# Rebalancing of the scatter chains' start, the pacing of the accumulator clearing, and the point at which edge loading waits for the stored node products

A Trainium2 kernel in raw Bass, reviewed for correctness before it was run.

## The reference

~~~python
import numpy as np
import jax
import jax.numpy as jnp
def _softmax(x, axis=-1):
    return jax.nn.softmax(x, axis=axis)
def _gelu(x):
    return jax.nn.gelu(x, approximate=True)
def _silu(x):
    return jax.nn.silu(x)
def _sigmoid(x):
    return jax.nn.sigmoid(x)
def _layernorm(x, axis=-1, eps=1e-05):
    m = jnp.mean(x, axis=axis, keepdims=True)
    v = jnp.var(x, axis=axis, keepdims=True)
    return (x - m) / jnp.sqrt(v + eps)
def _scatter_add(tgt, idx, src, axis=0):
    return tgt.at[idx].add(src)
def _segment_sum(src, seg, n):
    return jax.ops.segment_sum(src, seg, n)
kernel_name = 'mk_gnn_resnorm_d1_gnn_r8_01353a'
def setup_inputs(seed: int=0):
    np.random.seed(seed)
    _w = jnp.asarray
    def _rec_inputs():
        import jax
        import jax.numpy as jnp
        _gk = jax.random.key(seed)
        x = -0.000202 + 1 * jax.random.normal(jax.random.fold_in(_gk, 1), (12500, 128), jnp.float32)
        _s = jax.random.randint(jax.random.fold_in(_gk, 2), (100000,), 0, 12500, jnp.int32)
        _d = jax.random.randint(jax.random.fold_in(_gk, 3), (100000,), 0, 12500, jnp.int32)
        _loop = jnp.arange(12500, dtype=jnp.int32)
        src = jnp.concatenate([_s, _d, _loop])
        dst = jnp.concatenate([_d, _s, _loop])
        _o = jnp.argsort(dst, stable=True)
        src = src[_o]
        dst = dst[_o]
        edge_attr3_1x20 = jax.random.uniform(jax.random.fold_in(_gk, 11), (212500, 1, 20), jnp.float32, 0.0, 1)
        edge_weight1 = jax.random.uniform(jax.random.fold_in(_gk, 13), (212500, 1), jnp.float32, 0.0, 0.999999)
        return (x, src, dst, edge_attr3_1x20, edge_weight1)
    x, src, dst, edge_attr3_1x20, edge_weight1 = _rec_inputs()
    def _L0_gnn_setup():
        import jax, jax.numpy as jnp
        import numpy as np
        N_ATOMS = 6250
        N_PAIRS = 75000
        D_FEAT = 128
        D_FILT = 128
        N_RBF = 20
        def ssp(x):
            return jax.nn.softplus(x) - jnp.log(2.0).astype(x.dtype)
        key = jax.random.key(seed)
        ks = jax.random.split(key, 12)
        inp = {'x': jax.random.normal(ks[0], (N_ATOMS, D_FEAT), dtype=jnp.float32), 'pairlist': jax.random.randint(ks[1], (2, N_PAIRS), 0, N_ATOMS, dtype=jnp.int64), 'f_ij': jax.random.uniform(ks[2], (N_PAIRS, 1, N_RBF), dtype=jnp.float32), 'f_ij_cutoff': jax.random.uniform(ks[3], (N_PAIRS, 1), dtype=jnp.float32), 'W_in': jax.random.normal(ks[4], (D_FEAT, D_FILT), dtype=jnp.float32) * 0.05, 'W_f1': jax.random.normal(ks[5], (N_RBF, D_FILT), dtype=jnp.float32) * 0.05, 'b_f1': jnp.zeros((D_FILT,), dtype=jnp.float32), 'W_f2': jax.random.normal(ks[6], (D_FILT, D_FILT), dtype=jnp.float32) * 0.05, 'b_f2': jnp.zeros((D_FILT,), dtype=jnp.float32), 'W_o1': jax.random.normal(ks[7], (D_FILT, D_FEAT), dtype=jnp.float32) * 0.05, 'b_o1': jnp.zeros((D_FEAT,), dtype=jnp.float32), 'W_o2': jax.random.normal(ks[8], (D_FEAT, D_FEAT), dtype=jnp.float32) * 0.05, 'b_o2': jnp.zeros((D_FEAT,), dtype=jnp.float32)}
        return inp
    _L0_gnn_all = _L0_gnn_setup()
    _L0_gnn_in = {k: v for k, v in _L0_gnn_all.items() if k in ('W_in', 'W_f1', 'b_f1', 'W_f2', 'b_f2', 'W_o1', 'b_o1', 'W_o2', 'b_o2')}
    del _L0_gnn_all
    return {'x': x, 'src': src, 'dst': dst, 'edge_attr3_1x20': edge_attr3_1x20, 'edge_weight1': edge_weight1, 'L0_gnn_W_in': _L0_gnn_in['W_in'], 'L0_gnn_W_f1': _L0_gnn_in['W_f1'], 'L0_gnn_b_f1': _L0_gnn_in['b_f1'], 'L0_gnn_W_f2': _L0_gnn_in['W_f2'], 'L0_gnn_b_f2': _L0_gnn_in['b_f2'], 'L0_gnn_W_o1': _L0_gnn_in['W_o1'], 'L0_gnn_b_o1': _L0_gnn_in['b_o1'], 'L0_gnn_W_o2': _L0_gnn_in['W_o2'], 'L0_gnn_b_o2': _L0_gnn_in['b_o2']}
def reference(x, src, dst, edge_attr3_1x20, edge_weight1, L0_gnn_W_in, L0_gnn_W_f1, L0_gnn_b_f1, L0_gnn_W_f2, L0_gnn_b_f2, L0_gnn_W_o1, L0_gnn_b_o1, L0_gnn_W_o2, L0_gnn_b_o2):
    import jax
    import jax.numpy as jnp
    def _L0_gnn_ref(x, pairlist, f_ij, f_ij_cutoff, W_in, W_f1, b_f1, W_f2, b_f2, W_o1, b_o1, W_o2, b_o2):
        import jax, jax.numpy as jnp
        import numpy as np
        N_ATOMS = 6250
        N_PAIRS = 75000
        D_FEAT = 128
        D_FILT = 128
        N_RBF = 20
        def ssp(x):
            return jax.nn.softplus(x) - jnp.log(2.0).astype(x.dtype)
        n_atoms = x.shape[0]
        h = x @ W_in
        Wij = ssp(f_ij[:, 0, :] @ W_f1 + b_f1) @ W_f2 + b_f2
        idx_i = pairlist[0]
        idx_j = pairlist[1]
        x_ij = h[idx_j] * Wij * f_ij_cutoff
        agg = jax.ops.segment_sum(x_ij, idx_i, num_segments=n_atoms)
        out = ssp(agg @ W_o1 + b_o1) @ W_o2 + b_o2
        return out
    edge_index = jnp.stack([src, dst])
    x = _layernorm(x + _L0_gnn_ref(x, edge_index, edge_attr3_1x20, edge_weight1, L0_gnn_W_in, L0_gnn_W_f1, L0_gnn_b_f1, L0_gnn_W_f2, L0_gnn_b_f2, L0_gnn_W_o1, L0_gnn_b_o1, L0_gnn_W_o2, L0_gnn_b_o2), axis=-1)
    return x
_drawn_inputs = setup_inputs
def setup_inputs(seed=0):
    import zlib
    import numpy as np
    out = dict(_drawn_inputs(seed))
    spreads = {'L0_gnn_b_f1': (0.0, 0.8),
     'L0_gnn_b_f2': (0.0, 0.975),
     'L0_gnn_b_o1': (0.0, 2.0),
     'L0_gnn_b_o2': (0.0, 0.8)}
    factors = {'edge_attr3_1x20': 8.0, 'edge_weight1': 4.033, 'L0_gnn_W_f1': 6.949, 'L0_gnn_W_f2': 5.469}
    for name, (base, spread) in spreads.items():
        noise = np.random.default_rng([zlib.crc32(name.encode()), seed]).standard_normal(out[name].shape)
        drawn = base * np.exp(spread * noise) if base else spread * noise
        out[name] = jnp.asarray(drawn.astype(out[name].dtype))
    for name, factor in factors.items():
        out[name] = (out[name] * factor).astype(out[name].dtype)
    return out
~~~

## The kernel before

This version passed the check below.

Parts that the change does not touch are left out, as marked.

~~~python
import numpy as np
import concourse.bass as bass
from concourse import mybir
from contextlib import ExitStack
P = 128
ATOMS, FEAT, EDGES, RBF = 12500, 128, 212500, 20
TILES_PER_GROUP = 4
GROUP = TILES_PER_GROUP * P
SECTION = 2 * GROUP
SECTIONS = -(-EDGES // SECTION)
GROUPS = 2 * SECTIONS
TILES = GROUPS * TILES_PER_GROUP
EDGE_ROWS = SECTIONS * SECTION
BATCH = 4 * P
BATCHES = -(-ATOMS // BATCH)
ROWS = BATCHES * BATCH
SPARE = ROWS - 2 * P
CHAINS = 4
FIRST_CHAINS, FIRST_GROUPS = 2, 8
UNROLL = 6
SECTION_SLOTS = 3
NODE_SLOTS = 4
CLEAR = 2
ZERO_ROWS = 20
PARTS = 3
MERGED_SLOTS = 3
EPS = 1e-5
assert SPARE >= ATOMS and SECTIONS % 2 == 0
assert UNROLL * TILES_PER_GROUP % CHAINS == 0 and UNROLL % (2 * SECTION_SLOTS) == 0 and UNROLL % MERGED_SLOTS == 0
def gnn_program(nc, x_rows, x_cols, src_row, dst_row, src_col, dst_col, cut_col, rbf_t,
                w_in, w_f1, b_f1, w_f2, b_f2, w_o1, b_o1, w_o2, b_o2, lane, eye, out):
    f32, bf16, i16, i32, u32 = (mybir.dt.float32, mybir.dt.bfloat16, mybir.dt.int16,
                                mybir.dt.int32, mybir.dt.uint32)
    ALU, ACT, AX = mybir.AluOpType, mybir.ActivationFunctionType, mybir.AxisListType
    ds = bass.ds
    ctx = ExitStack()
    with ctx:
        def sb(name, shape, dt):
            return ctx.enter_context(nc.sbuf_tensor(name, shape, dt))
        def sem(name):
            return ctx.enter_context(nc.semaphore(name))
        def sems(name, n):
            return [sem(f"{name}{k}") for k in range(n)]
        h_parts = nc.dram_tensor("h_parts", [ROWS, PARTS * FEAT], bf16).ap()
        src16 = nc.dram_tensor("src16", [SECTIONS, SECTION], i16).ap()
        dst16 = nc.dram_tensor("dst16", [SECTIONS, SECTION], i16).ap()
        base_dram = nc.dram_tensor("base_dram", [1, SECTIONS], f32).ap()
        span_dram = nc.dram_tensor("span_dram", [1, SECTIONS], f32).ap()
        accum = [nc.dram_tensor(f"accum{q}", [ROWS, FEAT], f32).ap() for q in range(CHAINS)]
        w_in_sb = sb("w_in_sb", [P, FEAT], f32)
        w_f1_sb = sb("w_f1_sb", [P, FEAT], f32)
        w_f2_sb = sb("w_f2_sb", [P, FEAT], f32)
        w_o1_sb = sb("w_o1_sb", [P, FEAT], f32)
        w_o2_sb = sb("w_o2_sb", [P, FEAT], f32)
        eye_sb = sb("eye_sb", [P, P], f32)
        eye16 = sb("eye16", [P, P], bf16)
        lane_sb = sb("lane_sb", [P, 4], f32)
        ones16 = sb("ones16", [P, GROUP], bf16)
        shared_a = sb("shared_a", [P, 3 * GROUP * 7 // 2], f32)
        bias_row = shared_a[0:1, 0:3 * GROUP]
        bias_rest = shared_a[0:1, 3 * GROUP:6 * GROUP]
        bias_part = shared_a[0:1, 6 * GROUP:].bitcast(bf16).rearrange("o (t e) -> o t e", t=PARTS)
        acc_part = shared_a[:, 0:2 * 2 * 4 * FEAT].rearrange("p (s n e) -> p s n e", s=2, n=2)
        bias3 = sb("bias3", [P, 3, GROUP], bf16)
        zero_rows = sb("zero_rows", [P, ZERO_ROWS, FEAT], f32)
        cut_sb = sb("cut_sb", [P, TILES], f32)
        src_raw = sb("src_raw", [P, TILES], i32)
        src_f = sb("src_f", [P, TILES], f32)
        spare_gap = sb("spare_gap", [P, TILES], f32)
        dst_idx = sb("dst_idx", [P, TILES], i32)
        base_lane = sb("base_lane", [P, SECTIONS], f32)
        base_reg = sb("base_reg", [1, SECTIONS], i32)
# ... lines 73 to 75 left out
        HALF = SECTIONS // 2
        shared_b = sb("shared_b", [P, NODE_SLOTS * CHAINS * 4 * FEAT], f32)
        row32 = shared_b[0:HALF, 0:4 * SECTION].bitcast(i32).rearrange("p (a e) -> p a e", a=2)
        row16 = shared_b[0:HALF, 4 * SECTION:6 * SECTION].bitcast(i16).rearrange("p (a e) -> p a e", a=2)
        acc_in = shared_b[:, :].rearrange("p (s q e) -> p s q e", s=NODE_SLOTS, q=CHAINS)
        base_f = sb("base_f", [HALF, 2], f32)
        top_f = sb("top_f", [HALF, 2], f32)
# ... lines 83 to 92 left out
        act1 = sb("act1", [P, 2, GROUP], f32)
        h_cut = sb("h_cut", [P, 2, TILES_PER_GROUP, FEAT], f32)
        msg = sb("msg", [P, 2, TILES_PER_GROUP, FEAT + 1], f32)
        merged = sb("merged", [P, MERGED_SLOTS, TILES_PER_GROUP, FEAT], f32)
        gap = sb("gap", [P, MERGED_SLOTS, TILES_PER_GROUP], f32)
        row_idx = sb("row_idx", [P, MERGED_SLOTS, TILES_PER_GROUP], i32)
        gath_idx = sb("gath_idx", [P, 2, TILES_PER_GROUP], i32)
        gath = sb("gath", [P, 2, TILES_PER_GROUP, PARTS * FEAT], bf16)
        x_in = sb("x_in", [P, NODE_SLOTS, BATCH], f32)
        h_out = sb("h_out", [P, NODE_SLOTS, 4, PARTS, FEAT], bf16)
# ... lines 103 to 111 left out
        ps_z = ctx.enter_context(nc.psum_tensor("ps_z", [P, 2, GROUP], f32))
        ps_w = ctx.enter_context(nc.psum_tensor("ps_w", [P, 2, GROUP], f32))
        ps_h = ctx.enter_context(nc.psum_tensor("ps_h", [P, 2, GROUP], f32))
        ps_m = ctx.enter_context(nc.psum_tensor("ps_m", [P, 2, GROUP], f32))
        ps_hx = [ps_z[:, 0, :], ps_z[:, 1, :], ps_w[:, 0, :], ps_w[:, 1, :]]
        M = FEAT + 1
        const_in, bias_in, bias_dve, bias_ready = sem("const_in"), sem("bias_in"), sem("bias_dve"), sem("bias_ready")
        col_in, row_in, dst_in, idx_dve = sem("col_in"), sem("row_in"), sem("dst_in"), sem("idx_dve")
        row_out, base_out, base_in, prep_done = sem("row_out"), sem("base_out"), sem("base_in"), sem("prep_done")
        zero_set, zeroed = sem("zero_set"), sems("zeroed", CHAINS)
        w_in_loaded, padded = sem("w_in_loaded"), sem("padded")
        x_loaded = sems("x_loaded", NODE_SLOTS)
        h_mm, h_hi, h_r1, h_mid, h_lo = (sem(n) for n in ("h_mm", "h_hi", "h_r1", "h_mid", "h_lo"))
        h_stored = sems("h_stored", NODE_SLOTS)
        rbf_loaded, src_loaded = sems("rbf_loaded", SECTION_SLOTS), sems("src_loaded", SECTION_SLOTS)
        dst_loaded, win_loaded = sems("dst_loaded", SECTION_SLOTS), sems("win_loaded", SECTION_SLOTS)
# ... lines 128 to 133 left out
        az_done, az2_done = sem("az_done"), sem("az2_done")
        added = sems("added", CHAINS)
        acc_loaded, res_loaded, out_stored = sems("acc_loaded", NODE_SLOTS), sems("res_loaded", NODE_SLOTS), sems("out_stored", NODE_SLOTS)
        (pair_sums, agg_done, aggt_mm, aggt_done, z2_done, ez2_done, y2_done, ssp2_done, o_done, res_done,
# ... lines 138 to 141 left out
        CONST_DMAS, COL_DMAS, PREP_STEPS = 7, 2, 11
# ... lines 143 to 150 left out
        FIRST_TILES = FIRST_GROUPS * TILES_PER_GROUP
        def chain(i, c, q):
            first = isinstance(i, int) and group(i, c) < FIRST_GROUPS
            return (c * TILES_PER_GROUP + q) % (FIRST_CHAINS if first else CHAINS)
        def chain_scatters(i, c, q):
            if isinstance(i, int) and group(i, c) < FIRST_GROUPS:
                return (group(i, c) * TILES_PER_GROUP + q) // FIRST_CHAINS
            more = FIRST_TILES // FIRST_CHAINS if chain(i, c, q) < FIRST_CHAINS else 0
            return i * (UNROLL * TILES_PER_GROUP // CHAINS) + (
                (c * TILES_PER_GROUP + q) // CHAINS + more - FIRST_TILES // CHAINS)
        def scatters_in_all(k):
            return (TILES - FIRST_TILES) // CHAINS + (FIRST_TILES // FIRST_CHAINS if k < FIRST_CHAINS else 0)
        def exists(i, c):
            return not isinstance(i, int) or 0 <= UNROLL * i + c < GROUPS
        def there(i, c):
            return not isinstance(i, int) or 0 <= NODE_SLOTS * i + c < BATCHES
        def slot_dmas(i, c):
            return (i + (c // NODE_SLOTS + 1)) * 16
        def dmas_in_all(slot):
            return 16 * len(range(slot, BATCHES, NODE_SLOTS))
        def needed(value):
            return not isinstance(value, int) or value > 0
        def pipeline(engine, step, count, unroll, lead, lag, peeled=0):
            first, last = max(-(-(lag + 3) // unroll), peeled), (count - lead) // unroll
            for c in range(-lead, unroll * first):
                step(0, c)
            with engine.Fori(first, last) as i:
                for c in range(unroll):
                    step(i, c)
            for c in range(count - unroll * last + lag):
                step(last, c)
        def over_edges(engine, step, lead, lag):
            peeled = -(-(FIRST_GROUPS + lag + MERGED_SLOTS) // UNROLL)
            pipeline(engine, step, GROUPS, UNROLL, lead, lag, peeled)
        def over_batches(engine, step, lead=0, lag=0):
            pipeline(engine, step, BATCHES, NODE_SLOTS, lead, lag)
        block = ctx.enter_context(nc.Block())
        @block.sync
        def _(sp):
            def h_load(i, c):
                if not there(i, c):
                    return
                b = i * NODE_SLOTS + c
                if needed(b - NODE_SLOTS + 1):
                    sp.wait_ge(h_mm, b - NODE_SLOTS + 1)
                    sp.nop(nofuse=True)
                sp.dma_start(x_in[:, c % NODE_SLOTS, :], x_cols[:, ds(b * BATCH, BATCH)]).then_inc(
                    x_loaded[c % NODE_SLOTS], 16)
            def h_store(i, c):
                if not there(i, c):
                    return
                b = i * NODE_SLOTS + c
                sp.wait_ge(h_lo, b + 1)
                sp.nop(nofuse=True)
                sp.dma_start(h_parts[ds(b * BATCH, BATCH), :].rearrange("(p k) f -> p (k f)", k=4),
                             h_out[:, c % NODE_SLOTS, :, :, :].rearrange("p k t f -> p (k t f)")).then_inc(
                    h_stored[c % NODE_SLOTS], 16)
            def h_step(i, c):
                h_load(i, c + 3)
                h_store(i, c - 1)
            sp.dma_start(w_in_sb[:, :], w_in).then_inc(w_in_loaded, 16)
            over_batches(sp, h_step, lead=3, lag=1)
            for slot in range(NODE_SLOTS):
                sp.wait_ge(h_stored[slot], dmas_in_all(slot))
            sp.wait_ge(row_out, 32)
            sp.wait_ge(prep_done, PREP_STEPS)
            def load_section(i, c, windows):
                slot, before = section_slot(c), group(i, c) - 2 * SECTION_SLOTS + 2
                if windows:
                    first = sp.value_load(base_reg[0:1, ds(section(i, c), 1)], min_val=0, max_val=ROWS - P)
                if needed(before):
                    sp.wait_ge(z_done, before)
                    sp.nop(nofuse=True)
                sp.dma_start(rbf_in[0:RBF + 1, slot, :], rbf_t[:, ds(section(i, c) * SECTION, SECTION)]).then_inc(
                    rbf_loaded[slot], 16)
                if needed(before):
                    sp.wait_ge(pick_done, before)
                    sp.nop(nofuse=True)
                sp.dma_start(dst_rep[:, slot, :], dst16[ds(section(i, c), 1), :].to_broadcast([P, SECTION])).then_inc(
                    dst_loaded[slot], 16)
                if windows:
                    if needed(before):
                        sp.wait_ge(hg_done, before)
                        sp.nop(nofuse=True)
                    sp.dma_start(h_win[:, slot, :, :].rearrange("p t f -> p (t f)"),
                                 h_parts[ds(first, P), :]).then_inc(win_loaded[slot], 16)
                if needed(before):
                    sp.wait_ge(same_done, before)
                    sp.nop(nofuse=True)
                sp.dma_start(src_rep[:, slot, :], src16[ds(section(i, c), 1), :].to_broadcast([P, SECTION])).then_inc(
                    src_loaded[slot], 16)
            def load_all(windows):
                def step(i, c):
                    if exists(i, c) and c % 2 == 0:
                        load_section(i, c, windows)
                over_edges(sp, step, 0, 0)
            sp.wait_ge(padded, 3)
            wide = sp.value_load(wide_flag[0:1, 0:1], min_val=0, max_val=1)
            with sp.If(wide < 1):
                load_all(True)
            with sp.Else():
                load_all(False)
            for q in range(CHAINS):
                sp.wait_ge(added[q], 16 * scatters_in_all(q))
            def acc_load(i, c):
                if not there(i, c):
                    return
                b = i * NODE_SLOTS + c
                if needed(b - NODE_SLOTS + 1):
                    sp.wait_ge(pair_sums, b - NODE_SLOTS + 1)
                    sp.nop(nofuse=True)
                for q in range(CHAINS):
                    sp.dma_start(acc_in[:, c % NODE_SLOTS, q, :],
                                 accum[q][ds(b * BATCH, BATCH), :].rearrange("(p k) f -> p (k f)", k=4)).then_inc(
                        acc_loaded[c % NODE_SLOTS], 16)
            def res_load(i, c):
                if not there(i, c):
                    return
                b = i * NODE_SLOTS + c
                if needed(b - NODE_SLOTS + 1):
                    sp.wait_ge(res_done, b - NODE_SLOTS + 1)
                    sp.nop(nofuse=True)
                sp.dma_start(x_in[:, c % NODE_SLOTS, :],
                             x_rows[ds(b * BATCH, BATCH), :].rearrange("(p k) f -> p (k f)", k=4)).then_inc(
                    res_loaded[c % NODE_SLOTS], 16)
            def out_store(i, c):
                if not there(i, c):
                    return
                b = i * NODE_SLOTS + c
                sp.wait_ge(norm_done, b + 1)
                sp.nop(nofuse=True)
                rows = BATCH
                if isinstance(i, int) and b == BATCHES - 1:
                    rows = ATOMS - b * BATCH
                sp.dma_start(out[ds(b * BATCH, rows), :].rearrange("(p k) f -> p (k f)", k=4),
                             y_out[0:rows // 4, c % NODE_SLOTS, :, :].rearrange("p k f -> p (k f)")).then_inc(
                    out_stored[c % NODE_SLOTS], 16)
            def out_step(i, c):
                acc_load(i, c + 3)
                res_load(i, c)
                out_store(i, c - 6)
            over_batches(sp, out_step, lead=3, lag=6)
            for slot in range(NODE_SLOTS):
                sp.wait_ge(out_stored[slot], dmas_in_all(slot))
        @block.gpsimd
        def _(pool):
            nc.gpsimd.memset(w_f1_sb[:, :], 0.0).then_inc(padded, 1)
            nc.gpsimd.memset(bias3[:, :, :], 0.0).then_inc(padded, 1)
            pool.dma_start(row32[:, 0, :], src_row).then_inc(row_in, 16)
            pool.dma_start(row32[:, 1, :], dst_row).then_inc(row_in, 16)
            pool.dma_start(lane_sb[:, :], lane).then_inc(const_in, 16)
            for k, b in enumerate((b_f2, b_o1, b_o2)):
                pool.dma_start(bias_row[:, k * GROUP:(k + 1) * GROUP].rearrange("o (r f) -> o r f", r=4),
                               b.unsqueeze(1).to_broadcast([1, 4, FEAT])).then_inc(bias_in, 16)
            pool.dma_start(eye_sb[:, :], eye).then_inc(const_in, 16)
            pool.dma_start(src_raw[:, :], src_col).then_inc(col_in, 16)
            pool.dma_start(cut_sb[:, :], cut_col).then_inc(col_in, 16)
            pool.wait_ge(padded, 2)
            pool.dma_start(w_f1_sb[0:RBF, :], w_f1).then_inc(const_in, 16)
            pool.dma_start(w_f1_sb[RBF:RBF + 1, :], b_f1).then_inc(const_in, 16)
            pool.dma_start(w_f2_sb[:, :], w_f2).then_inc(const_in, 16)
            pool.dma_start(w_o1_sb[:, :], w_o1).then_inc(const_in, 16)
            pool.dma_start(w_o2_sb[:, :], w_o2).then_inc(const_in, 16)
            nc.gpsimd.memset(zero_rows[:, :, :], 0.0).then_inc(zero_set, 1)
            nc.gpsimd.memset(rbf_in[:, :, :], 0.0).then_inc(padded, 1)
            pool.wait_ge(idx_dve, 2)
            pool.dma_start(src16.rearrange("(p a) e -> p (a e)", a=2), row16[:, 0, :]).then_inc(row_out, 16)
            pool.dma_start(dst16.rearrange("(p a) e -> p (a e)", a=2), row16[:, 1, :]).then_inc(row_out, 16)
            pool.wait_ge(idx_dve, 6)
            pool.dma_start(base_dram.rearrange("o (p a) -> (o p) a", a=2), base_f[:, :]).then_inc(base_out, 16)
            pool.dma_start(span_dram.rearrange("o (p a) -> (o p) a", a=2), span_f[:, :]).then_inc(base_out, 16)
            pool.wait_ge(bias_dve, 4)
            for t in range(PARTS):
                pool.dma_start(bias3[t:t + 1, :, :].rearrange("o b e -> o (b e)"),
                               bias_part[:, t, :]).then_inc(bias_ready, 16)
            pool.wait_ge(base_out, 32)
            pool.dma_start(span_row[:, :], span_dram).then_inc(base_in, 16)
            pool.dma_start(base_lane[:, :], base_dram.to_broadcast([P, SECTIONS])).then_inc(base_in, 16)
            pool.wait_ge(zero_set, 1)
            rows_each = ROWS // P
            pool.wait_ge(h_mm, BATCHES - 4)
            for q in range(FIRST_CHAINS):
                for r in range(0, rows_each, ZERO_ROWS):
                    pool.dma_start(accum[q].rearrange("(p r) f -> p r f", r=rows_each)[:, r:r + ZERO_ROWS, :],
                                   zero_rows[:, :, :]).then_inc(zeroed[q], 16)
            pool.wait_ge(prep_done, PREP_STEPS)
            for slot in range(NODE_SLOTS):
                pool.wait_ge(h_stored[slot], dmas_in_all(slot))
            def scatter(i, c):
                if not exists(i, c):
                    return
                pool.wait_ge(copied, group(i, c) + 1)
                pool.wait_ge(idx_done, group(i, c) + 1)
                for q in range(TILES_PER_GROUP):
                    k = chain(i, c, q)
                    if needed(chain_scatters(i, c, q)):
                        pool.wait_ge(added[k], chain_scatters(i, c, q) * 16)
                        pool.nop(nofuse=True)
                    else:
                        pool.wait_ge(zeroed[k], 16 * (ROWS // P // ZERO_ROWS))
                    nc.gpsimd.indirect_dma_start(
                        out=accum[k],
                        out_offset=bass.IndirectOffsetOnAxis(
                            ap=row_idx[:, c % MERGED_SLOTS, q:q + 1].bitcast(u32), axis=0),
                        in_=merged[:, c % MERGED_SLOTS, q, :], in_offset=None,
                        compute_op=ALU.add).then_inc(added[k], 16)
            def gather(i, c):
                if not exists(i, c):
                    return
                if needed(group(i, c) - 1):
                    pool.wait_ge(hg_done, group(i, c) - 1)
                nc.gpsimd.tensor_copy(gath_idx[:, c % 2, :], dst_idx[:, ds(group(i, c) * 4, 4)]).then_inc(gath_listed, 1)
                pool.wait_ge(gath_listed, group(i, c) + 1)
                pool.nop(nofuse=True)
                for q in range(TILES_PER_GROUP):
                    nc.gpsimd.indirect_dma_start(
                        out=gath[:, c % 2, q, :], out_offset=None, in_=h_parts,
                        in_offset=bass.IndirectOffsetOnAxis(
                            ap=gath_idx[:, c % 2, q:q + 1].bitcast(u32), axis=0),
                    ).then_inc(gathered[c % 2], 16)
            def general(i, c):
                gather(i, c + 2)
                scatter(i, c)
            wide = pool.value_load(wide_flag[0:1, 0:1], min_val=0, max_val=1)
            with pool.If(wide < 1):
                over_edges(pool, scatter, 0, 0)
            with pool.Else():
                pool.dma_start(dst_idx[:, :], dst_col).then_inc(dst_in, 16)
                pool.wait_ge(dst_in, 16)
                over_edges(pool, general, 2, 0)
            def add_pairs(i, c):
                if not there(i, c):
                    return
                b, slot = i * NODE_SLOTS + c, c % 2
                pool.wait_ge(acc_loaded[c % NODE_SLOTS], slot_dmas(i, c) * CHAINS)
                if needed(b - 1):
                    pool.wait_ge(agg_done, b - 1)
                for k in range(CHAINS // 2):
                    last = nc.gpsimd.tensor_tensor(acc_part[:, slot, k, :], acc_in[:, c % NODE_SLOTS, 2 * k, :],
                                                   acc_in[:, c % NODE_SLOTS, 2 * k + 1, :], ALU.add)
                last.then_inc(pair_sums, 1)
            over_batches(pool, add_pairs)
        @block.tensor
        def _(pe):
            pe.wait_ge(w_in_loaded, 16)
            def h_product(i, c):
# ... lines 397 to 402 left out
                for k in range(4):
                    last = nc.tensor.matmul(ps_hx[slot][:, k * FEAT:(k + 1) * FEAT],
                                            x_in[:, slot, k * P:(k + 1) * P], w_in_sb[:, :], start=True, stop=True)
                last.then_inc(h_mm, 1)
            over_batches(pe, h_product)
            pe.wait_ge(h_r1, BATCHES)
            pe.wait_ge(const_in, 16 * CONST_DMAS)
            pe.wait_ge(bias_ready, 16 * 3)
# ... lines 411 to 422 left out
            def pick_rows(i, c, windows):
                if not exists(i, c):
                    return
                if windows:
                    if c % 2 == 0:
                        pe.wait_ge(win_loaded[section_slot(c)], section_loads(i, c))
                    pe.wait_ge(pick_done, group(i, c) + 1)
                else:
                    pe.wait_ge(gathered[c % 2], (i * (UNROLL // 2) + (c // 2 + 1)) * 16 * TILES_PER_GROUP)
                if needed(group(i, c) - 1):
                    pe.wait_ge(hcut_done, group(i, c) - 1)
                for q in range(TILES_PER_GROUP):
                    for t in range(PARTS):
                        if windows:
                            lhs, rhs = pick[:, c % 2, q * P:(q + 1) * P], h_win[:, section_slot(c), t, :]
                        else:
                            lhs, rhs = eye16[:, :], gath[:, c % 2, q, t * FEAT:(t + 1) * FEAT]
                        last = nc.tensor.matmul(ps_h[:, c % 2, q * FEAT:(q + 1) * FEAT], lhs, rhs,
                                                start=(t == 0), stop=(t == PARTS - 1))
                last.then_inc(hg_done, 1)
            def filter_out(i, c):
# ... lines 444 to 448 left out
                nc.tensor.matmul(ps_w[:, c % 2, :], ones16[:, 0:P], bias3[:, 0, :], start=True, stop=False)
                for q in range(TILES_PER_GROUP):
                    last = nc.tensor.matmul(ps_w[:, c % 2, q * FEAT:(q + 1) * FEAT],
                                            act1[:, c % 2, q * P:(q + 1) * P], w_f2_sb[:, :],
                                            start=False, stop=(q == TILES_PER_GROUP - 1))
                last.then_inc(w_done, 1)
            def merge(i, c):
# ... lines 456 to 459 left out
                if needed(group(i, c)):
                    pe.wait_ge(copied, group(i, c))
                for q in range(TILES_PER_GROUP):
                    last = nc.tensor.matmul(ps_m[:, q // 2, (q % 2) * M:(q % 2 + 1) * M],
                                            same[:, c % 2, q * P:(q + 1) * P], msg[:, c % 2, q, :],
# ... lines 465 to 501 left out
                if not there(i, c):
                    return
                b, slot = i * NODE_SLOTS + c, c % 2
                pe.wait_ge(ssp2_done, b + 1)
                if needed(b - 1):
                    pe.wait_ge(res_done, b - 1)
                nc.tensor.matmul(ps_h[:, slot, :], ones16[:, 0:P], bias3[:, 2, :], start=True, stop=False)
                for k in range(4):
                    last = nc.tensor.matmul(ps_h[:, slot, k * FEAT:(k + 1) * FEAT],
                                            act1[:, slot, k * P:(k + 1) * P], w_o2_sb[:, :],
                                            start=False, stop=(k == 3))
                last.then_inc(o_done, 1)
            def out_step(i, c):
                agg_transpose(i, c)
                out_first(i, c - 1)
                out_second(i, c - 2)
            over_batches(pe, out_step, lag=2)
        @block.scalar
        def _(act):
            nc.scalar.preload_act_table_set("natural_log_exp_and_others")
            def h_first(i, c):
                if not there(i, c):
                    return
                b, slot = i * NODE_SLOTS + c, c % NODE_SLOTS
                act.wait_ge(h_mm, b + 1)
                if needed(b - NODE_SLOTS + 1):
                    act.wait_ge(h_stored[slot], slot_dmas(i, c) - 16)
                nc.scalar.copy(h_out[:, slot, :, 0, :],
                               ps_hx[slot].rearrange("p (k f) -> p k f", k=4)).then_inc(h_hi, 1)
            def h_second(i, c):
                if not there(i, c):
                    return
                b, slot = i * NODE_SLOTS + c, c % NODE_SLOTS
                act.wait_ge(h_r1, b + 1)
                nc.scalar.copy(h_out[:, slot, :, 1, :], h_rest[:, slot, :, :]).then_inc(h_mid, 1)
            def h_step(i, c):
                h_first(i, c)
                h_second(i, c - 1)
            over_batches(act, h_step, lag=1)
            act.wait_ge(zero_set, 1)
            act.wait_ge(col_in, 16 * COL_DMAS)
            act.wait_ge(prep_done, PREP_STEPS)
            def clear_step(i, c):
                if not isinstance(i, int) or i > 0:
                    return
                pieces = [(q, r) for q in range(FIRST_CHAINS, CHAINS) for r in range(0, ROWS // P, ZERO_ROWS)]
                for q, r in pieces[max(CLEAR * c, 0):max(CLEAR * (c + 1), 0)]:
                    act.dma_start(accum[q].rearrange("(p r) f -> p r f", r=ROWS // P)[:, r:r + ZERO_ROWS, :],
                                  zero_rows[:, :, :]).then_inc(zeroed[q], 16)
            def abs_step(i, c):
                if not exists(i, c):
                    return
                act.wait_ge(z_done, group(i, c) + 1)
                if needed(group(i, c) - 1):
                    act.wait_ge(ez_done, group(i, c) - 1)
                nc.scalar.activation(az[:, c % 2, :], ps_z[:, c % 2, :], ACT.Abs).then_inc(az_done, 1)
            def exp_step(i, c):
                if not exists(i, c):
                    return
                act.wait_ge(az_done, group(i, c) + 1)
                if needed(group(i, c) - 1):
                    act.wait_ge(y_done, group(i, c) - 1)
                nc.scalar.activation(ez[:, c % 2, :], az[:, c % 2, :], ACT.Exp, scale=-1.0).then_inc(ez_done, 1)
            def ln_step(i, c):
                if not exists(i, c):
                    return
                act.wait_ge(ez_done, group(i, c) + 1)
                if needed(group(i, c) - 1):
                    act.wait_ge(ssp_done, group(i, c) - 1)
                nc.scalar.activation(yz[:, c % 2, :], ez[:, c % 2, :], ACT.Ln, bias=half_sb[:, 0:1],
                                     scale=0.5).then_inc(y_done, 1)
            def cut_step(i, c):
                if not exists(i, c):
                    return
                act.wait_ge(hg_done, group(i, c) + 1)
                if needed(group(i, c) - 1):
                    act.wait_ge(msg_done, group(i, c) - 1)
                for q in range(TILES_PER_GROUP):
                    last = nc.scalar.activation(h_cut[:, c % 2, q, :], ps_h[:, c % 2, q * FEAT:(q + 1) * FEAT],
                                                ACT.Copy, scale=cut_sb[:, ds(group(i, c) * TILES_PER_GROUP + q, 1)])
                last.then_inc(hcut_done, 1)
            def copy_merged(i, c):
                if not exists(i, c):
                    return
                act.wait_ge(gap_done, group(i, c) + 1)
                back = c - MERGED_SLOTS
                for q in range(TILES_PER_GROUP):
                    if exists(i, back):
                        act.wait_ge(added[chain(i, back, q)], (chain_scatters(i, back, q) + 1) * 16)
                nc.scalar.copy(
                    merged[:, c % MERGED_SLOTS, :, :].rearrange("p (a b) f -> p a b f", a=2),
                    ps_m[:, :, 0:2 * M].rearrange("p a (b m) -> p a b m", m=M)[:, :, :, 0:FEAT]).then_inc(copied, 1)
# ... lines 594 to 651 left out
        def _(dve):
# ... lines 653 to 658 left out
            by_section = row32[:, 1, :].rearrange("p (a e) -> p a e", a=2)
            nc.vector.tensor_reduce(top_f[:, :], by_section, AX.X, ALU.max).then_inc(idx_dve, 1)
            nc.vector.tensor_reduce(base_f[:, :], by_section, AX.X, ALU.min).then_inc(idx_dve, 1)
            dve.wait_ge(idx_dve, 4)
            nc.vector.tensor_scalar(base_f[:, :], base_f[:, :], float(ROWS - P), None, ALU.min).then_inc(idx_dve, 1)
            dve.wait_ge(idx_dve, 5)
            nc.vector.tensor_tensor(span_f[:, :], top_f[:, :], base_f[:, :], ALU.subtract).then_inc(idx_dve, 1)
# ... lines 666 to 702 left out
            nc.vector.tensor_copy(base_reg[:, :], base_lane[0:1, :]).then_inc(prep_done, 1)
            nc.vector.tensor_reduce(span_max[:, :], span_row[:, :], AX.X, ALU.max).then_inc(prep_done, 1)
            dve.wait_ge(prep_done, 9)
            nc.vector.tensor_scalar(base_lane[:, :], base_lane[:, :], lane_sb[:, 0:1], None,
# ... lines 707 to 732 left out
            def ssp_step(i, c):
# ... lines 734 to 738 left out
                nc.vector.scalar_tensor_tensor(out=act1[:, c % 2, :], in0=ps_z[:, c % 2, :], scalar=0.0,
                                               in1=yz[:, c % 2, :], op0=ALU.max, op1=ALU.add).then_inc(ssp_done, 1)
            def msg_step(i, c):
                if not exists(i, c):
# ... lines 743 to 749 left out
            def idx_step(i, c):
# ... lines 751 to 753 left out
                nc.vector.scalar_tensor_tensor(
                    out=gap[:, c % MERGED_SLOTS, :].rearrange("p (a b) -> p a b", a=2),
                    in0=ps_m[:, :, 0:2 * M].rearrange("p a (b m) -> p a b m", m=M)[:, :, :, FEAT],
                    scalar=lane_sb[:, 1:2],
                    in1=spare_gap[:, ds(group(i, c) * TILES_PER_GROUP, TILES_PER_GROUP)].rearrange(
                        "p (a b) -> p a b", a=2),
                    op0=ALU.is_ge, op1=ALU.mult).then_inc(gap_done, 1)
                dve.wait_ge(gap_done, group(i, c) + 1)
                back = c - MERGED_SLOTS
                for q in range(TILES_PER_GROUP):
                    if exists(i, back):
                        dve.wait_ge(added[chain(i, back, q)], (chain_scatters(i, back, q) + 1) * 16)
                nc.vector.tensor_tensor(row_idx[:, c % MERGED_SLOTS, :], gap[:, c % MERGED_SLOTS, :],
                                        src_f[:, ds(group(i, c) * TILES_PER_GROUP, TILES_PER_GROUP)],
                                        ALU.add).then_inc(idx_done, 1)
            def edge_step(i, c):
# ... lines 770 to 784 left out
            def out_ssp(i, c):
# ... lines 786 to 791 left out
                nc.vector.scalar_tensor_tensor(out=act1[:, slot, :], in0=ps_w[:, slot, :], scalar=0.0,
                                               in1=yz[:, slot, :], op0=ALU.max, op1=ALU.add).then_inc(ssp2_done, 1)
            def residual(i, c):
                if not there(i, c):
# ... lines 796 to 835 left out
def kernel(x, src, dst, edge_attr3_1x20, edge_weight1, L0_gnn_W_in, L0_gnn_W_f1, L0_gnn_b_f1, L0_gnn_W_f2,
# ... lines 837 to 839 left out
    x, src, dst = np.asarray(x), np.asarray(src), np.asarray(dst)
    more_edges, more_rows = EDGE_ROWS - EDGES, ROWS - ATOMS
    x_rows = np.concatenate([x, np.zeros((more_rows, FEAT), x.dtype)])
    src_all = np.concatenate([src, np.full(more_edges, SPARE, src.dtype)])
# ... lines 844 to 853 left out
    arrays = {
        "x_rows": x_rows,
        "x_cols": np.ascontiguousarray(x_rows.reshape(BATCHES, P, 4, FEAT).transpose(3, 0, 2, 1).reshape(FEAT, ROWS)),
        "src_row": src_all.reshape(SECTIONS // 2, 2 * SECTION), "dst_row": dst_all.reshape(SECTIONS // 2, 2 * SECTION),
        "src_col": columns(src_all), "dst_col": columns(dst_all), "cut_col": columns(cut_all),
# ... lines 859 to 867 left out
    args = [nc.dram_tensor(name, a.shape, mybir.dt.from_np(a.dtype), kind="ExternalInput").ap()
            for name, a in arrays.items()]
    out = nc.dram_tensor("out", (ATOMS, FEAT), mybir.dt.float32, kind="ExternalOutput").ap()
# ... lines 871 to 874 left out
~~~

## The change

The change shortens the start of the edge phase. Three accumulator chains instead of two serve the first six groups. Pool clears those three in 10-row pieces with about two DMAs outstanding, and ScalarE clears the fourth in 5-row pieces during those groups. The sync engine no longer waits for every `h_parts` store before its first section loads; only the first `h_win` load, which reads that tensor, waits.

~~~diff
--- before.py
+++ after.py
@@ -15,18 +15,18 @@
 BATCHES = -(-ATOMS // BATCH)
 ROWS = BATCHES * BATCH
 SPARE = ROWS - 2 * P
 CHAINS = 4
-FIRST_CHAINS, FIRST_GROUPS = 2, 8
+FIRST_CHAINS, FIRST_GROUPS = 3, 6
 UNROLL = 6
 SECTION_SLOTS = 3
 NODE_SLOTS = 4
-CLEAR = 2
-ZERO_ROWS = 20
+ZERO_ROWS, LATE_ZERO_ROWS = 10, 5
 PARTS = 3
 MERGED_SLOTS = 3
 EPS = 1e-5
 assert SPARE >= ATOMS and SECTIONS % 2 == 0
+assert FIRST_GROUPS * TILES_PER_GROUP % (FIRST_CHAINS * CHAINS) == 0
 assert UNROLL * TILES_PER_GROUP % CHAINS == 0 and UNROLL % (2 * SECTION_SLOTS) == 0 and UNROLL % MERGED_SLOTS == 0
 def gnn_program(nc, x_rows, x_cols, src_row, dst_row, src_col, dst_col, cut_col, rbf_t,
                 w_in, w_f1, b_f1, w_f2, b_f2, w_o1, b_o1, w_o2, b_o2, lane, eye, out):
     f32, bf16, i16, i32, u32 = (mybir.dt.float32, mybir.dt.bfloat16, mybir.dt.int16,
@@ -209,10 +209,8 @@
                 h_load(i, c + 3)
                 h_store(i, c - 1)
             sp.dma_start(w_in_sb[:, :], w_in).then_inc(w_in_loaded, 16)
             over_batches(sp, h_step, lead=3, lag=1)
-            for slot in range(NODE_SLOTS):
-                sp.wait_ge(h_stored[slot], dmas_in_all(slot))
             sp.wait_ge(row_out, 32)
             sp.wait_ge(prep_done, PREP_STEPS)
             def load_section(i, c, windows):
                 slot, before = section_slot(c), group(i, c) - 2 * SECTION_SLOTS + 2
@@ -231,8 +229,11 @@
                 if windows:
                     if needed(before):
                         sp.wait_ge(hg_done, before)
                         sp.nop(nofuse=True)
+                    if isinstance(i, int) and group(i, c) == 0:
+                        for k in range(NODE_SLOTS):
+                            sp.wait_ge(h_stored[k], dmas_in_all(k))
                     sp.dma_start(h_win[:, slot, :, :].rearrange("p t f -> p (t f)"),
                                  h_parts[ds(first, P), :]).then_inc(win_loaded[slot], 16)
                 if needed(before):
                     sp.wait_ge(same_done, before)
@@ -327,13 +328,15 @@
             pool.dma_start(span_row[:, :], span_dram).then_inc(base_in, 16)
             pool.dma_start(base_lane[:, :], base_dram.to_broadcast([P, SECTIONS])).then_inc(base_in, 16)
             pool.wait_ge(zero_set, 1)
             rows_each = ROWS // P
-            pool.wait_ge(h_mm, BATCHES - 4)
-            for q in range(FIRST_CHAINS):
-                for r in range(0, rows_each, ZERO_ROWS):
-                    pool.dma_start(accum[q].rearrange("(p r) f -> p r f", r=rows_each)[:, r:r + ZERO_ROWS, :],
-                                   zero_rows[:, :, :]).then_inc(zeroed[q], 16)
+            pieces = [(q, r) for q in range(FIRST_CHAINS) for r in range(0, rows_each, ZERO_ROWS)]
+            for n, (q, r) in enumerate(pieces):
+                if n >= 2:
+                    before = pieces[n - 2]
+                    pool.wait_ge(zeroed[before[0]], (before[1] // ZERO_ROWS + 1) * 16)
+                pool.dma_start(accum[q].rearrange("(p r) f -> p r f", r=rows_each)[:, r:r + ZERO_ROWS, :],
+                               zero_rows[:, :, :]).then_inc(zeroed[q], 16)
             pool.wait_ge(prep_done, PREP_STEPS)
             for slot in range(NODE_SLOTS):
                 pool.wait_ge(h_stored[slot], dmas_in_all(slot))
             def scatter(i, c):
@@ -346,9 +349,10 @@
                     if needed(chain_scatters(i, c, q)):
                         pool.wait_ge(added[k], chain_scatters(i, c, q) * 16)
                         pool.nop(nofuse=True)
                     else:
-                        pool.wait_ge(zeroed[k], 16 * (ROWS // P // ZERO_ROWS))
+                        rows = ZERO_ROWS if k < FIRST_CHAINS else LATE_ZERO_ROWS
+                        pool.wait_ge(zeroed[k], 16 * (ROWS // P // rows))
                     nc.gpsimd.indirect_dma_start(
                         out=accum[k],
                         out_offset=bass.IndirectOffsetOnAxis(
                             ap=row_idx[:, c % MERGED_SLOTS, q:q + 1].bitcast(u32), axis=0),
@@ -541,14 +545,15 @@
             act.wait_ge(zero_set, 1)
             act.wait_ge(col_in, 16 * COL_DMAS)
             act.wait_ge(prep_done, PREP_STEPS)
             def clear_step(i, c):
-                if not isinstance(i, int) or i > 0:
-                    return
-                pieces = [(q, r) for q in range(FIRST_CHAINS, CHAINS) for r in range(0, ROWS // P, ZERO_ROWS)]
-                for q, r in pieces[max(CLEAR * c, 0):max(CLEAR * (c + 1), 0)]:
-                    act.dma_start(accum[q].rearrange("(p r) f -> p r f", r=ROWS // P)[:, r:r + ZERO_ROWS, :],
-                                  zero_rows[:, :, :]).then_inc(zeroed[q], 16)
+                if not isinstance(i, int) or group(i, c) >= FIRST_GROUPS:
+                    return
+                pieces = [(q, r) for q in range(FIRST_CHAINS, CHAINS) for r in range(0, ROWS // P, LATE_ZERO_ROWS)]
+                each = -(-len(pieces) // FIRST_GROUPS)
+                for q, r in pieces[max(each * c, 0):max(each * (c + 1), 0)]:
+                    act.dma_start(accum[q].rearrange("(p r) f -> p r f", r=ROWS // P)[:, r:r + LATE_ZERO_ROWS, :],
+                                  zero_rows[:, 0:LATE_ZERO_ROWS, :]).then_inc(zeroed[q], 16)
             def abs_step(i, c):
                 if not exists(i, c):
                     return
                 act.wait_ge(z_done, group(i, c) + 1)
~~~

## The check

The check is the build for the chip, then a run in the instruction-level simulator with its race detector on. The run must end, and the outputs must be finite and agree with the reference within bounds. The ways it can end:

A. it passes
B. a data race: two accesses to the same memory (SBUF, PSUM or DRAM) that nothing orders, a PSUM bank conflict among them
C. a semaphore race: a wait that different increments can meet, or an increment or clear that is not ordered with a wait and can change what the wait sees
D. deadlock or hang: instructions wait on each other for ever, whether the build finds the cycle, the simulator stops, or the run times out
E. NaN or inf turns up in an output or on the way
F. wrong values: finite, but they differ from the reference by more than the check allows
G. a read of memory that was never written or still holds another tile's data, or an access out of bounds
H. the build refuses the kernel: no space, an operand or instruction that the hardware rules do not allow, or a check of the builder such as low-precision accumulation
I. the chip stops the program with an error

## The review, before the run

Sizes: ROWS = 12800, so 100 rows per partition; GROUPS = 416, TILES = 1664, FIRST_TILES = 24.

**Chain bookkeeping: safe.**
- In groups 0 to 5, tile t goes to chain t % 3 with t // 3 scatters before it, so each of the three chains gets 8.
- For later groups, `chain_scatters` gives g - 6 + 8 for chains 0 to 2 and g - 6 for chain 3. Group 6 therefore waits for 8·16 on chains 0 to 2, and for `zeroed[3]` on chain 3.
- `scatters_in_all` gives 418, 418, 418 and 410, which sum to 1664.
- `peeled` is at least ceil((6 + lag + 3) / 6). No symbolic trip, not even its `back` group, falls below group 6.

**Zeroing totals: safe.**
- Chains 0 to 2 get 10 pieces each and `scatter` waits for 160. Chain 3 gets 20 pieces and `scatter` waits for 320.
- `each` is 4, so ScalarE issues the 20 pieces at c = 0..4. Negative c gives empty slices, and the guard on `group(i, c)` stops later integer trips.
- `zero_rows[:, 0:LATE_ZERO_ROWS, :]` fits the 10-row buffer. Both issuing engines wait for `zero_set`.
- The final read of `accum` follows `added`, which follows the full zero wait.

**Moved `h_stored` wait: safe.**
- With windows, the first call has i = 0 and c = 0, and all four slots are waited for before the first read of `h_parts`. Later loads follow in program order.
- In the wide branch the sync engine does not read `h_parts`, and Pool keeps its own wait on all slots.
- With windows, the DMA loads that now start earlier use `rbf_in`, `dst_rep` and `dst16`. They remain covered by `padded`, `row_out` and `prep_done`. The sync engine has already passed `h_lo` for every batch, so only the stores themselves can still be in flight.

**Removed `h_mm` wait: safe for data.** Nothing else touches `accum` at that time, so it only paced the traffic.

**Pool's new throttle: least trusted.** For n >= 2 the code runs `pool.wait_ge(zeroed[before[0]], (before[1] // ZERO_ROWS + 1) * 16)` with `before = pieces[n - 2]`. At that point piece n - 1 has also been issued, usually on the same semaphore.

Take n = 2. DMAs 0 and 1 both add 16 to `zeroed[0]`, nothing orders their completions, and the wait asks for 16. It can be met by DMA 0 alone, by DMA 1 alone, or by 8 increments from each. The Trainium skill's "DMA: Bandwidth & Descriptors" states this case: a DMA's 16 increments come from engines that finish independently, so a second DMA in flight on the semaphore can fill the count meant for the first. Being on one queue does not order completion.

Of the 28 throttle waits, 26 are of this kind. Only n = 11 and n = 21 are unambiguous, because they ask for a chain's full 160.

The old loop never waited on a partial `zeroed` count; the only wait was for the total. Every other visible DMA semaphore is waited on in one of two ways:
- in full, as with `const_in` and `bias_ready`;
- with one generation in flight, as with the per-slot `x_loaded`, `h_stored` and `gathered`, or the `added` chains, where each scatter waits for the one before it.

The partial waits carry no data dependency. All pieces write disjoint rows from a constant source, and scatters wait for the total. A wrong release would cost only pacing, so the values would stay right. The check, however, has its race detector on, and a wait that different sets of unordered increments can satisfy is a semaphore race whatever it protects. One semaphore per parity of n, or a wait for piece n - 1 before each issue, would remove it. The passing outcome depends on the detector treating DMAs of one queue as completing in order, and no line of the kernel establishes that.

**Other classes.** No deadlock appears, since the throttle depends only on DMAs Pool has already issued. SBUF use shrinks. The constants and the new assertion hold, 24 % 12 being 0. Numerics change only in how the early tiles are shared among the chains.

Chances: A 0.27, B 0.03, C 0.63, D 0.02, E 0.01, F 0.01, G 0.01, H 0.02, I 0.00.

Forecast: C.

## The result

The version failed with a semaphore race.

~~~text
SemaphoreRace: Pool (I-971) waits for semaphore $113 zeroed0 >= 16, which can be met by Pool (I-968) (incremented it to 16) and also by Pool (I-969) (incremented it to 32): on hardware the wait may pass after either.
~~~

## The repair

A later version passed the same check. Against the failing version:

~~~diff
--- before.py
+++ after.py
@@ -323,23 +323,22 @@
             pool.wait_ge(bias_dve, 4)
             for t in range(PARTS):
                 pool.dma_start(bias3[t:t + 1, :, :].rearrange("o b e -> o (b e)"),
                                bias_part[:, t, :]).then_inc(bias_ready, 16)
             pool.wait_ge(base_out, 32)
             pool.dma_start(span_row[:, :], span_dram).then_inc(base_in, 16)
             pool.dma_start(base_lane[:, :], base_dram.to_broadcast([P, SECTIONS])).then_inc(base_in, 16)
             pool.wait_ge(zero_set, 1)
             rows_each = ROWS // P
-            pieces = [(q, r) for q in range(FIRST_CHAINS) for r in range(0, rows_each, ZERO_ROWS)]
-            for n, (q, r) in enumerate(pieces):
+            for n in range(FIRST_CHAINS * (rows_each // ZERO_ROWS)):
+                q, r = n % FIRST_CHAINS, n // FIRST_CHAINS * ZERO_ROWS
                 if n >= 2:
-                    before = pieces[n - 2]
-                    pool.wait_ge(zeroed[before[0]], (before[1] // ZERO_ROWS + 1) * 16)
+                    pool.wait_ge(zeroed[(n - 2) % FIRST_CHAINS], ((n - 2) // FIRST_CHAINS + 1) * 16)
                 pool.dma_start(accum[q].rearrange("(p r) f -> p r f", r=rows_each)[:, r:r + ZERO_ROWS, :],
                                zero_rows[:, :, :]).then_inc(zeroed[q], 16)
             pool.wait_ge(prep_done, PREP_STEPS)
             for slot in range(NODE_SLOTS):
                 pool.wait_ge(h_stored[slot], dmas_in_all(slot))
             def scatter(i, c):
                 if not exists(i, c):
                     return
                 pool.wait_ge(copied, group(i, c) + 1)
~~~

## Why

**The fault.** The new clearing loop on Pool paces itself with a count that two DMAs in flight share. The lines are:

`before = pieces[n - 2]`
`pool.wait_ge(zeroed[before[0]], (before[1] // ZERO_ROWS + 1) * 16)`

The list is built as `pieces = [(q, r) for q in range(FIRST_CHAINS) for r in range(0, rows_each, ZERO_ROWS)]`. With 100 rows per partition and `ZERO_ROWS` of 10, all ten pieces of chain 0 come first, then ten of chain 1, then ten of chain 2. Neighbouring pieces therefore almost always add to the same semaphore.

**The message, by arithmetic.**
- n = 0 and n = 1 issue without a wait. Both DMAs carry `.then_inc(zeroed[q], 16)` with q = 0.
- At n = 2, `before` is `(0, 0)`, so the wait asks `zeroed[0]` for (0 // 10 + 1) · 16 = 16. It is meant to say that piece 0 has landed.
- Piece 1 is already in flight on the same semaphore, and nothing orders its completion against piece 0.

The tool says this: a wait for `zeroed0 >= 16` can be met by I-968, which brought the count to 16, and by I-969, which brought it to 32. By those counts the two are the DMAs of n = 0 and n = 1, and I-971 belongs to the wait of n = 2. I-970 is not named in the message.

The same shape recurs. There are 30 pieces and 28 throttle waits. Only n = 11 and n = 21 ask for a chain's full 160 after the loop has moved to the next chain. The other 26 ask for less than the total already issued on that semaphore.

**The repair.** The lines that cure it are `q, r = n % FIRST_CHAINS, n // FIRST_CHAINS * ZERO_ROWS` and `pool.wait_ge(zeroed[(n - 2) % FIRST_CHAINS], ((n - 2) // FIRST_CHAINS + 1) * 16)`. Pieces now go round the three chains.

Before DMA n is issued, DMAs 0 to n - 1 have been issued. Of these, n - 1 is on another chain than n - 2, because three chains separate neighbours. The next DMA on the chain of n - 2 is n + 1, which Pool issues only after this wait.

So the wait asks for everything issued so far on that semaphore. The earlier DMA on that chain, n - 5, was already waited for at n - 3. For n = 2 the wait is still `zeroed[0] >= 16`, but only DMA 0 has touched `zeroed[0]`; DMA 1 went to `zeroed[1]`.

This is a cure and not a silencing. The throttle still allows two DMAs outstanding, and the count now does identify piece n - 2.

Coverage is unchanged. n runs from 0 to 29, so each chain gets r = 0, 10, …, 90, and the total of 160 that `scatter` waits for still holds.

**What has nothing to do with it.** The three-chain start, the removed `h_mm` wait, the moved `h_stored` waits and the 5-row clearing on ScalarE all stay in the version that passed. `zeroed[3]` is filled by 20 DMAs but is waited for only as a total, `16 * (ROWS // P // rows)`.

**What stays open.** The message names one wait, so the other 25 are read from the code and not shown by the run. Other cures, such as waiting for piece n - 1 before each issue, were not run.

## On a chip

On a chip the wait could indeed pass early, since the Trainium skill's "DMA: Bandwidth & Descriptors" says that increments of a later DMA can fill a count meant for an earlier one on the same semaphore. By the code, wrong values would not follow: the pieces write disjoint rows from a constant source and `scatter` waits for the full total, so only the pacing would be loose. No chip run is shown.

## The review in hindsight

The review was right. The step that decided it was to list, for the wait at n = 2, what had already been issued on the same semaphore: "At that point piece n - 1 has also been issued, usually on the same semaphore." It then asked which increments could make up 16, and the tool named the same wait and the same two DMAs.

It also kept two questions apart. It found that "The partial waits carry no data dependency" and still forecast a failure, because the detector judges the wait and not the harm. The count of 26 ambiguous waits out of 28 holds when worked through.

No real flaw shows in the printed lines. Its proposed cures differ from the repair used, which spreads neighbouring pieces over the chains' existing semaphores, and they were not run.

## What to carry to other kernels

When a change adds a throttle to a stream of DMAs, list for each wait every DMA already issued on that semaphore. If the count asked for is less than their total and more than one may still be in flight, the count does not say which has landed. Give each DMA in flight its own semaphore, for example by going round more semaphores than the depth of the throttle, so that each wait asks for all that was issued on its semaphore. A wait that only paces traffic is held to the same rule by the race detector.
